# A change to a kernel

A Trainium2 kernel in raw Bass. Each change is traced through the code before it is run; then its result is given, and at the end why.

## The inputs

From the reference program:

~~~python
kernel_name = 'mk_sandwich_d1_jaxref_r4_043234'
_drawn_inputs = setup_inputs
def setup_inputs(seed: int=0):
    np.random.seed(seed)
    _w = jnp.asarray
    def _L0_attn_setup():
        import jax, jax.numpy as jnp
        import numpy as np
        D_MODEL = 256
        N_HEADS = 32
        HEAD_DIM = D_MODEL // N_HEADS
        EPS = 1e-05
        key = jax.random.key(seed)
        ks = jax.random.split(key, 6)
        B, S = (2, 512)
        scale = 1.0 / np.sqrt(D_MODEL)
        return {'x': jax.random.normal(ks[0], (B, S, D_MODEL), dtype=jnp.float32), 'Wqkv_w': jax.random.normal(ks[1], (3 * D_MODEL, D_MODEL), dtype=jnp.float32) * scale, 'Wqkv_b': jax.random.normal(ks[2], (3 * D_MODEL,), dtype=jnp.float32) * 0.01, 'gn_w': jnp.ones((D_MODEL,), dtype=jnp.float32), 'gn_b': jnp.zeros((D_MODEL,), dtype=jnp.float32), 'out_w': jax.random.normal(ks[3], (D_MODEL, D_MODEL), dtype=jnp.float32) * scale, 'out_b': jax.random.normal(ks[4], (D_MODEL,), dtype=jnp.float32) * 0.01}
    _L0_attn_in = _L0_attn_setup()
    def _L0_ffn_setup():
        import jax, jax.numpy as jnp
        import numpy as np
        TOP_K = 2
        def _ffn(x, gw, uw, dw):
            return jax.nn.silu(x @ gw.T) * (x @ uw.T) @ dw.T
        key = jax.random.key(seed)
        ks = jax.random.split(key, 8)
        w = lambda k, shape: jax.random.normal(k, shape, jnp.float32) * 0.02
        return dict(x=jax.random.normal(ks[0], (4, 512, 256), jnp.float32), gate_w=w(ks[1], (8, 256)), expert_gate=w(ks[2], (8, 704, 256)), expert_up=w(ks[3], (8, 704, 256)), expert_down=w(ks[4], (8, 256, 704)), shared_gate=w(ks[5], (704, 256)), shared_up=w(ks[6], (704, 256)), shared_down=w(ks[7], (256, 704)))
    _L0_ffn_in = _L0_ffn_setup()
    _d = {'L0_attn_x': _L0_attn_in['x'], 'L0_attn_Wqkv_w': _L0_attn_in['Wqkv_w'], 'L0_attn_Wqkv_b': _L0_attn_in['Wqkv_b'], 'L0_attn_gn_w': _L0_attn_in['gn_w'], 'L0_attn_gn_b': _L0_attn_in['gn_b'], 'L0_attn_out_w': _L0_attn_in['out_w'], 'L0_attn_out_b': _L0_attn_in['out_b'], 'L0_ffn_gate_w': _L0_ffn_in['gate_w'], 'L0_ffn_expert_gate': _L0_ffn_in['expert_gate'], 'L0_ffn_expert_up': _L0_ffn_in['expert_up'], 'L0_ffn_expert_down': _L0_ffn_in['expert_down'], 'L0_ffn_shared_gate': _L0_ffn_in['shared_gate'], 'L0_ffn_shared_up': _L0_ffn_in['shared_up'], 'L0_ffn_shared_down': _L0_ffn_in['shared_down']}
    _x0 = _d['L0_attn_x']
    _d['L0_attn_x'] = jax.random.normal(jax.random.fold_in(jax.random.key(seed), 1), (8, 512, 256), dtype=_x0.dtype)
    del _x0
    return _d
def setup_inputs(seed=0):
    import zlib
    import numpy as np
    out = dict(_drawn_inputs(seed))
    spreads = {'L0_attn_gn_w': (1.0, 0.2), 'L0_attn_gn_b': (0.0, 0.1)}
    factors = {}
    for name, (base, spread) in spreads.items():
        noise = np.random.default_rng([zlib.crc32(name.encode()), seed]).standard_normal(out[name].shape)
        drawn = base * np.exp(spread * noise) if base else spread * noise
        out[name] = jnp.asarray(drawn.astype(out[name].dtype))
    for name, factor in factors.items():
        out[name] = (out[name] * factor).astype(out[name].dtype)
    return out
~~~

## The kernel

This version passes the check below. Parts that the changes do not touch are left out, as marked.

~~~python
from contextlib import ExitStack
import concourse.bass as bass
from concourse import mybir
F32 = mybir.dt.float32
F16 = mybir.dt.float16
I32 = mybir.dt.int32
BF16 = mybir.dt.bfloat16
ALU = mybir.AluOpType
ACT = mybir.ActivationFunctionType
AX = mybir.AxisListType
P = 128
B, S, D = 8, 512, 256
HD = 8
TOK = B * S
NT = S // P
KD = D // P
E = 8
F = 704
FC = 6
GU = 2 * F
GJ = GU // P
TW = 256
TT = TW // P
NTILE = 2 * TOK // TW + E - 1
NCOL = NTILE * TT
NTB = TOK // P
EPS = 1e-5
X_SCALE = 2.0 ** 11
SLOT_GU = 2 * KD * GU
SLOT_DN = FC * 2 * D
NSLOT = E + 1
NPRE = 7
ORDER = [("ctx",), ("G", 0), ("ctx_out",), ("G", 1), ("channel_stats",), ("H", 0), ("group_mean",), ("G", 2), ("H", 1), ("D", 0),
# ... lines 34 to 40 left out
START = [(-1, "busy", 9), (-1, "ln1_stats"), (-1, "busy", 1), (-1, "ln1_apply"), (-1, "turn1"), (-1, "busy", 8), (-1, "turn1_out"), (-1, "q"), (-1, "q_out"), (-1, "kv", 0),
# ... lines 42 to 49 left out
PE_FIRST, PE_SECOND = tuple(range(B)), (0, B - 1)
def turned_before(b, by_pe):
    n = sum(c < b for c in by_pe)
    return n, b - n
FIRST_HALF = ("ln1_stats", "ln1_apply", "turn1", "turn1_out", "q", "q_out", "kv", "kv_out", "state", "state_out")
PART_B = ((0, B - 1), (B - 1, B))
PART = tuple((NT * lo, NT * hi) for lo, hi in PART_B)
LAST_ORDER = [("ctx",), ("G", 0), ("ctx_out",), ("G", 1), ("channel_stats",), ("H", 0), ("group_mean",), ("H", 1), ("G", 2), ("group_var",),
         ("G", 3), ("H", 2), ("G", 4), ("ctx_norm",), ("H", 3), ("H", 4), ("out",), ("route_probs", 0), ("G", 5), ("lno_stats",),
         ("D", 0), ("G", 6), ("H", 5), ("G", 7), ("D", 1), ("D", 2), ("lno_apply",), ("G", 8), ("route_norm", 0), ("route_top1", 0), ("D", 3), ("H", 6),
         ("x2",), ("H", 7), ("D", 4), ("H", 8), ("D", 5), ("ln2_apply",), ("route_top2", 0), ("H", 9), ("D", 6), ("G", 9), ("D", 7),
         ("turn2",), ("G", 10), ("xhl",), ("H", 10), ("rows2",), ("G", 11), ("D", 8), ("logits",), ("H", 11), ("route_slots", 0), ("D", 9), ("logits_out",),
         ("D", 10), ("route_probs", 1), ("D", 11), ("route_weights", 0), ("route_positions", 0)]
TAIL = [("G", 0), ("H", 0), ("one_lo", 0), ("route_norm", 1), ("G", 1), ("route_top1", 1), ("G", 2), ("H", 1), ("D", 0), ("route_top2", 1), ("G", 3),
        ("H", 2), ("D", 1), ("route_slots", 1), ("one_lo", 1), ("route_weights", 1), ("G", 4), ("H", 3), ("D", 2), ("route_positions", 1), ("one_hi", 0),
        ("G", 5), ("H", 4), ("D", 3), ("one_lo", 2), ("one_lo", 3), ("invert", 0), ("invert", 1), ("G", 6), ("H", 5), ("D", 4), ("one_lo", 4), ("one_lo", 5),
        ("G", 7), ("H", 6), ("D", 5), ("invert", 2), ("invert", 3), ("one_lo", 6), ("one_lo", 7), ("one_hi", 1), ("G", 8), ("H", 7),
        ("invert", 4), ("invert", 5), ("invert", 6), ("invert", 7), ("route_indices", 0), ("D", 6), ("G", 9), ("H", 8), ("D", 7), ("route_counts",), ("G", 10),
        ("H", 9), ("D", 8), ("G", 11), ("H", 10), ("D", 9), ("H", 11), ("D", 10), ("D", 11), ("route_segments",), ("route_order",)]
PREP_AT = ((1, 4, 6, 8, 10, 19, 21, 23, 24, 26), (25, 27, 29, 30, 32, 33, 35, 37, 38, 39))
PREP_STEPS = (("max", 0), ("max", 1), ("max", 2), ("diag", 0), ("spread", 0), ("scale", 0), ("prep", 0), ("prep", 1), ("prep", 2), ("prep", 3))
LATE = {divmod(at, FC): (step[0], s, step[1]) for s in range(NPRE, NSLOT) for at, step in zip(PREP_AT[s - NPRE], PREP_STEPS)}
HOT_AT = (3, 5, 7, 9, 11, 13, 15, 17)
LATE |= {divmod(at, FC): ("one_hi", 0, g) for g, at in enumerate(HOT_AT)}
LATE |= {(0, 2): ("table", 0, 0)}
LATE |= {divmod(HOT_AT[-1] + 3, FC): ("indices", 0, 0)}
INVERT_AT = {divmod(at + 2, FC): g for g, at in enumerate(HOT_AT)}
GROUP = 4
DONE = [min(GROUP * b + 11, NTILE) for b in range(B)]
CTX, GMEAN, GVAR, OUT, TURN1, QU, TURN2, STATE, LOGIT = 0, 2, 3, 4, 6, 8, 14, 16, 17
KV_USES = [10, 11, 12, 13]
BANK = {CTX: 0, CTX + 1: 1, GMEAN: 2, GVAR: 3, OUT: 0, OUT + 1: 1, TURN1: 2, TURN1 + 1: 3, QU: 2, QU + 1: 3,
        10: 0, 11: 1, 12: 2, 13: 3, TURN2: 0, TURN2 + 1: 1, STATE: 2, LOGIT: 3}
USES_FIRST = [TURN1, TURN1 + 1, QU, QU + 1] + KV_USES + [STATE]
USES_SECOND = [CTX, CTX + 1, GMEAN, GVAR, OUT, OUT + 1, TURN2, TURN2 + 1, LOGIT]
TERMS = [(k, hw, hx) for k in range(KD) for hw, hx in ((0, 0), (0, 1), (1, 0))]
USES = {"ctx": (CTX, CTX + 1), "group_mean": (GMEAN,), "group_var": (GVAR,), "out": (OUT, OUT + 1), "turn1": (TURN1, TURN1 + 1), "q": (QU, QU + 1),
        "turn2": (TURN2, TURN2 + 1), "state": (STATE,), "logits": (LOGIT,)}
PROGRAM = [(step[0], step[1:]) for step in START]
PROGRAM += [(b, step) for b in range(1, B - 1) for step in ORDER if b < NPRE or not step[0].startswith("prep")]
PROGRAM += [(B - 1, step) for step in LAST_ORDER]
BANK_USES = [(b, n) for b, step in PROGRAM if not (step[0] == "turn1" and b + 1 not in PE_FIRST or step[0] == "turn2" and b not in PE_SECOND) for n in ((KV_USES[step[1]],) if step[0] == "kv" else USES.get(step[0], ()))]
def build(nc, x_in, gu_in, dn_in, wqkv_in, wout_in, cols_in, out):
    xf = x_in.rearrange("b s d -> (b s) d")
    of = out.rearrange("b s d -> (b s) d")
    with ExitStack() as ctx:
        def sb(name, cols, dt=F32, parts=P):
            return ctx.enter_context(nc.sbuf_tensor(name, [parts, cols], dt))
        def sem(name):
            return ctx.enter_context(nc.semaphore(name))
        xn2_d = nc.dram_tensor("xn2_d", (TOK, D + E), F32, kind="Internal").ap()
        x2_d = nc.dram_tensor("x2_d", (TOK, D), F32, kind="Internal").ap()
        acc_d = nc.dram_tensor("acc_d", (TOK + TT * P, D), F32, kind="Internal").ap()
# ... lines 103 to 119 left out
        NB = 6
# ... lines 121 to 175 left out
        LAST = len(PART) - 1
        def part_of(a, n, per=E):
            return a[:, PART[n][0] * per:PART[n][1] * per]
        OHB = NT
        OHG = NTB // OHB
        STATIC = E * TT
        REST = NCOL - STATIC
# ... lines 183 to 198 left out
        ps = [ctx.enter_context(nc.psum_tensor(f"ps{i}", [P, 512], F32)) for i in range(8)]
# ... lines 200 to 268 left out
        y_stored = sem("y_stored")
        rt_link = sem("rt_link")
        diff_made = sem("diff_made")
        exp_made = sem("exp_made")
        m_made = sem("m_made")
        counted = sem("counted")
        ranked = sem("ranked")
        rank_read = sem("rank_read")
        eid_made = sem("eid_made")
        first_hi_made = sem("first_hi_made")
        rest_hi_made = sem("rest_hi_made")
        onehot_lo_made = sem("onehot_lo_made")
        comb_made = sem("comb_made")
        comb_stored = sem("comb_stored")
        first_used = sem("first_used")
        rest_used = sem("rest_used")
        idx_made = sem("idx_made")
        idxc_made = sem("idxc_made")
        xg_loaded = [sem("xg_loaded0"), sem("xg_loaded1")]
        xt_turned = [sem("xt_turned0"), sem("xt_turned1")]
        idxs_made = sem("idxs_made")
        yw_made = sem("yw_made")
        scattered = sem("scattered")
        x2_loaded = sem("x2_loaded")
        x2_end_loaded = sem("x2_end_loaded")
        acc_loaded = sem("acc_loaded")
        acc_end_loaded = [sem("acc_end_loaded0"), sem("acc_end_loaded1")]
        order_made = sem("order_made")
        order_spread = sem("order_spread")
        last_loaded = sem("last_loaded")
        late_link = sem("late_link")
        mid_link = sem("mid_link")
        end_link = sem("end_link")
        cmb_ve = sem("cmb_ve")
        cmb_rstd = sem("cmb_rstd")
        cmb_nmr = sem("cmb_nmr")
        cmb_norm = sem("cmb_norm")
# ... lines 306 to 309 left out
        def wait(eng, s, value):
            if not (isinstance(value, int) and value <= 0):
                eng.wait_ge(s, value)
        def slot_gu(slot, h, k, j, n=1):
            return wgu[:, bass.ds(slot * SLOT_GU + ((h * KD + k) * GJ + j) * P, n * P)]
        def slot_dn(slot, c, h):
            return wdn[:, bass.ds(slot * SLOT_DN + (h * FC + c) * D, D)]
        def piece_of(slot, h, n):
            if n < KD:
                at = slot * SLOT_GU + (h * KD + n) * GU
                return wgu[:, at:at + GU]
            at = slot * SLOT_DN + (h * FC + (n - KD) * FC // 2) * D
            return wdn[:, at:at + FC // 2 * D]
        def staged(gu, dn, n):
            return gu[:, n * GU:(n + 1) * GU] if n < KD else dn[:, (n - KD) * FC // 2 * D:(n - KD + 1) * FC // 2 * D]
        def scale_of(slot, n, lo=0, hi=P):
            return sc[lo:hi, bass.ds(slot * 4 + n, 1)]
        def x1_ready(eng, b):
            n, m = turned_before(b, PE_FIRST)
            if b in PE_FIRST:
                eng.wait_ge(xq_lo, KD * (n + 1))
            else:
                eng.wait_ge(x1_turned, 16 * NT * (m + 1))
        def x2_count(b):
            n, m = turned_before(b, PE_SECOND)
            return (xhl_made, KD * (n + 1)) if b in PE_SECOND else (x2_turned, 16 * NT * (m + 1))
        def x2_ready(eng, b):
            eng.wait_ge(*x2_count(b))
        def passed(eng):
            eng.sem_inc(wait_passed, 1)
        READ = {LOGIT: (logits_made, 1, 1), STATE: (state_made, 1, 1), GMEAN: (gmean_made, 1, 1), GVAR: (gvar_made, 1, 1)}
# ... lines 341 to 343 left out
        def rank_bank(n):
            return max_ps[:, 2 * P + E * PART[n][0]:2 * P + E * PART[n][1]]
        def inverted(n):
            return (att_ps[1][:, 0:STATIC], att_ps[3][:, 2 * P:2 * P + REST])[n]
        def y_bank(u, tt):
            return y_ps[u][:, tt * D:(tt + 1) * D]
        def att_bank(n):
            return att_ps[BANK[n]]
# ... lines 352 to 364 left out
        def use_done(eng, b, n):
            eng.wait_ge(att_done, BANK_USES.index((b, n)) + 1)
        NG = 4
        block = ctx.enter_context(nc.Block())
        @block.sync
        def _(sp):
            def load_x(b):
                sp.dma_start(xn, xf[bass.ds(b * S, S), :].rearrange("(t p) d -> p t d", p=P)).then_inc(x_loaded, 16)
            load_x(0)
            sp.dma_start(colg[:, 0:KD * E + 12], cols_in).then_inc(gate_loaded, 16)
            sp.dma_start(early, wqkv_in.rearrange("p (k c) -> p k c", k=KD)).then_inc(wqkv_staged, 16)
            sp.dma_start(attw[:, 1536:2048], wout_in).then_inc(setup_loaded, 16)
            def load_stage(s, gu, dn):
                sp.dma_start(gu, gu_in[s]).then_inc(stage_loaded, 16)
                sp.dma_start(dn, dn_in[s]).then_inc(stage_loaded, 16)
            def stage_slot(s):
                sp.wait_ge(prep_lo, s * NG)
                load_stage(s, stg_gu, stg_dn)
            def turn1(b):
                sp.wait_ge(rows1_made, turned_before(b, PE_FIRST)[1] + 1)
                use_done(sp, b - 2, KV_USES[NT - 1])
                for t in range(NT):
                    sp.dma_start_transpose(xq.rearrange("p h k s -> p (h k) s")[:, :, t * P:(t + 1) * P],
                                           rows1[:, t].rearrange("p h d -> p (h d)")).then_inc(x1_turned, 16)
            def turn2(b):
                sp.wait_ge(rows2_made, b + 1)
                if b > 1:
                    sp.wait_ge(gu_done, 2 * FC * (b - 1))
                for t in range(NT):
                    sp.dma_start_transpose(xhl_v[b % 2].rearrange("p h k s -> p (h k) s")[:, :, t * P:(t + 1) * P],
                                           rows2[:, t].rearrange("p h d -> p (h d)")).then_inc(x2_turned, 16)
            def batch(b):
                if b > 0:
                    sp.wait_ge(rows2_made, b)
                    if b - 1 in PE_SECOND:
                        use_done(sp, b - 1, TURN2 + 1)
                sp.dma_start(xres, xf[bass.ds(b * S, S), :].rearrange("(t p) d -> p t d", p=P)).then_inc(xres_loaded, 16)
                if b < B - 1 and b + 1 not in PE_FIRST:
                    turn1(b + 1)
                sp.wait_ge(x2_made, b + 1)
                sp.dma_start(x2_d[bass.ds(b * S, S), :].rearrange("(t p) d -> p t d", p=P), xres).then_inc(x2_stored, 16)
                if not isinstance(b, int) or b > 0:
                    store_shared(2 * b - 2)
                if b in PE_SECOND:
                    sp.wait_ge(rows2_made, b + 1)
                else:
                    turn2(b)
                sp.dma_start(xn2_d[bass.ds(b * S, S), 0:D].rearrange("(t p) d -> p t d", p=P),
                             rows2.rearrange("p t h d -> p t (h d)").bitcast(F32)).then_inc(xn2_stored, 16)
                if not isinstance(b, int) or b < B - 1:
                    if not isinstance(b, int) or b < B - 2:
                        use_done(sp, b, STATE)
                        load_x(b + 2)
                    if b < NPRE:
                        stage_slot(b + 1)
                if not isinstance(b, int) or b > 0:
                    store_shared(2 * b - 1)
            def store_shared(t):
                sp.wait_ge(y_made, (t + 3) * TT)
                sp.dma_start(acc_d[bass.ds(t * TW, TW), :].rearrange("(t p) d -> p t d", p=P),
                             ysb[:, :].rearrange("p (t d) -> p t d", t=TT)).then_inc(y_stored, 16)
            load_stage(0, stg_gu, stg_dn)
# ... lines 427 to 431 left out
            sp.wait_ge(x2_stored, B * 16)
            sp.wait_ge(xn2_stored, B * 16)
            sp.wait_ge(rows2_made, B)
            x2_ready(sp, B - 1)
            def store_comb(n):
                sp.wait_ge(comb_made, n + 1)
                lo, hi = PART[n]
                sp.dma_start(xn2_d[lo * P:hi * P, D:D + E].rearrange("(t p) e -> p t e", p=P),
                             part_of(r_t, n).rearrange("p (t e) -> p t e", e=E)).then_inc(comb_stored, 16)
            store_comb(0)
            store_comb(LAST)
            store_shared(2 * B - 2)
            for s in range(NPRE + 1, E):
                stage_slot(s)
            def batch_rows(src, n):
                return src[n * S:(n + 1) * S, :].rearrange("(p t) d -> p t d", t=NT)
            def turn_x(i):
                r = i % 2
                sp.wait_ge(xg_loaded[r], 16 * (i + 2 - r))
                sp.wait_ge(gu_done, FC * (2 * B - 2 if i < 2 else 2 * B + i - 1))
                for t in range(TT):
                    sp.dma_start_transpose(xt16[:, r].rearrange("p h k s -> p (h k) s")[:, :, t * P:(t + 1) * P],
                                           xg[:, r, t, 0:D].bitcast(F16)).then_inc(xt_turned[r], 16)
            def load_mid(b):
                if b > 0:
                    sp.wait_ge(out_stored, 16 * b)
                sp.dma_start(x2_mid, batch_rows(x2_d, b)).then_inc(x2_loaded, 16)
                sp.wait_ge(scattered, 16 * TT * DONE[b])
                sp.dma_start(y_mid, batch_rows(acc_d, b)).then_inc(acc_loaded, 16)
            def store_mid(b):
                sp.wait_ge(out_made, b + 1)
                sp.dma_start(batch_rows(of, b), x2_mid).then_inc(out_stored, 16)
            for i in range(NTILE):
                if i == 5:
                    sp.wait_ge(rest_used, OHG)
                    sp.dma_start(last_gu, gu_in[E]).then_inc(last_loaded, 16)
                    sp.dma_start(last_dn, dn_in[E]).then_inc(last_loaded, 16)
                turn_x(i)
                if i == 1:
                    store_shared(2 * B - 1)
# ... lines 472 to 488 left out
        def _(pool):
# ... lines 490 to 496 left out
            g.iota(iota_i, pattern=[[1, P]], base=0, channel_multiplier=0).then_inc(link_p, 1)
            pool.wait_ge(link_p, 7)
            g.affine_select(out=ident[:, :], in_=ident[:, :], compare_op=ALU.not_equal, fill=1.0, base=0,
                            pattern=[[-1, P]], channel_multiplier=1).then_inc(const_made, 1)
# ... lines 501 to 503 left out
            g.affine_select(out=m3, in_=m3, compare_op=ALU.is_ge, fill=0.0, base=0,
                            pattern=[[-HD, P // HD], [0, HD]], channel_multiplier=1).then_inc(link_p, 1)
            pool.wait_ge(link_p, 8)
            g.affine_select(out=m3, in_=m3, compare_op=ALU.is_ge, fill=0.0, base=HD - 1,
                            pattern=[[HD, P // HD], [0, HD]], channel_multiplier=-1).then_inc(const_made, 1)
# ... lines 509 to 511 left out
            g.iota(posi[:, E:2 * E], pattern=[[TOK, E]], base=0, channel_multiplier=0).then_inc(link_p, 1)
            pool.wait_ge(link_p, 11)
            g.tensor_copy(tokf[:, :], lohi_i[:, 0:NTB]).then_inc(const_made, 1)
            g.tensor_copy(rev[:, :], posi[:, 0:E]).then_inc(const_made, 1)
            g.tensor_copy(row_i[:, 0:1], lohi_i[:, 0:1]).then_inc(const_made, 1)
            def route_constants():
                g.tensor_copy(expert_at, posi[:, E:2 * E]).then_inc(const_made, 1)
                pool.wait_ge(const_made, 2)
                g.tensor_copy(upper16, upper[:, :]).then_inc(const_made, 1)
            def root(n, b, cols):
                pool.wait_ge(ve_made[n], b + 1)
                g.tensor_tensor(rstd[n][:, 0:cols], ve[n][:, 0:cols], mhalf[:, 0:cols], ALU.pow).then_inc(rstd_made[n], 1)
            def make_pick():
                g.memset(pick_f, 1.0).then_inc(pick_link, 1)
                pool.wait_ge(pick_link, 1)
                g.affine_select(out=pick_f, in_=pick_f, compare_op=ALU.is_ge, fill=0.0, base=0,
                                pattern=[[-3, NB], [0, P]], channel_multiplier=1).then_inc(pick_link, 1)
                pool.wait_ge(pick_link, 2)
                root(LN1, 0, NT)
                pool.wait_ge(xn_made, 1)
                g.affine_select(out=pick_f, in_=pick_f, compare_op=ALU.is_ge, fill=0.0, base=2,
                                pattern=[[3, NB], [0, P]], channel_multiplier=-1).then_inc(pick_link, 1)
                pool.wait_ge(pick_link, 3)
                g.tensor_copy(bias_blocks, pick_f.rearrange("p n m -> p (n m)")).then_inc(pick_made, 1)
            for b, step in PROGRAM:
                if step[0] == "ln1_stats":
                    if b < 0:
                        make_pick()
                    else:
                        root(LN1, b + 1, NT)
                    if b < 0:
                        route_constants()
                if step[0] == "ctx_norm":
                    root(GN, b, KD)
                if step[0] == "lno_stats":
                    root(LNO, b, NT)
                if step[0] == "x2":
                    root(LN2, b, NT)
            pool.wait_ge(idx_made, 2)
            pool.wait_ge(xn2_stored, B * 16)
            pool.wait_ge(comb_stored, 16 * len(PART))
            def gather_x(i, r, first):
                if not first:
                    pool.wait_ge(xt_turned[r], 16 * (i - r))
                    pool.wait_ge(yw_made, i - 1)
                    pool.wait_ge(xg_loaded[r], 16 * (i - r))
                rows = idx[:, i * TT:(i + 1) * TT] if first else idxc[:, 2 * r:2 * r + 2]
                if not first:
                    g.tensor_copy(rows, idx[:, bass.ds(i * TT, TT)]).then_inc(idxc_made, 1)
                    pool.wait_ge(idxc_made, i - 1)
                    passed(pool)
                for t in range(TT):
                    g.indirect_dma_start(xg[:, r, t, :], None, xn2_d[:, :],
                                         bass.IndirectOffsetOnAxis(ap=rows[:, t:t + 1], axis=0)).then_inc(xg_loaded[r], 16)
            def scatter(i, last=False):
                rows = idx_s[:, i * TT:(i + 1) * TT] if last else idxc[:, 4:6]
                pool.wait_ge(y_made, (2 * B + i + 3) * TT)
                wait(pool, scattered, 16 * TT * i)
                if not last:
                    g.tensor_copy(rows, idx_s[:, bass.ds(i * TT, TT)]).then_inc(idxs_made, 1)
                    pool.wait_ge(idxs_made, i + 1)
                    passed(pool)
                for t in range(TT):
                    g.indirect_dma_start(acc_d, bass.IndirectOffsetOnAxis(ap=rows[:, t:t + 1], axis=0), ysb[:, t * D:(t + 1) * D], None,
                                         compute_op=ALU.add).then_inc(scattered, 16)
            def mid_root(b):
                pool.wait_ge(cmb_ve, b + 1)
                g.tensor_tensor(rstd[0][:, :], ve[0][:, :], mhalf[:, :], ALU.pow).then_inc(cmb_rstd, 1)
            gather_x(0, 0, True)
            gather_x(1, 1, True)
            pool.wait_ge(y_stored, 16 * (2 * B + 1))
            pool.wait_ge(spare_rows, 16)
            gather_x(2, 0, False)
            for i in range(E + GROUP):
                if i + 3 == E:
                    pool.wait_ge(idx_made, 4)
                gather_x(i + 3, (i + 1) % 2, False)
                scatter(i)
            with pool.Fori(0, B - 2) as b:
                for j in range(GROUP):
                    i = GROUP * b + E + GROUP + j
# ... lines 593 to 600 left out
            for h in range(2):
                pool.wait_ge(cmb_ve, B + h)
                g.tensor_tensor(rstd[1 + h][:, 0:2], ve[1 + h][:, 0:2], mhalf[:, 0:2], ALU.pow).then_inc(cmb_rstd, 1)
        @block.scalar
        def _(act):
# ... lines 606 to 615 left out
            def weight_hi(lo, hi):
                a.activation(wqkvT[:, 0, :, lo:hi], early[:, :, lo:hi], ACT.Copy, scale=colv[:, 12:13]).then_inc(w_hi_made, 1)
            def gate_up(t, c, slot):
                q = t * FC + c
                act.wait_ge(gu_done, q + 1)
                passed(act)
                if c < FC - 1:
                    a.activation(silu[:, c % 2 * TW:(c % 2 + 1) * TW], gu_ps[c % 2][:, 0:TW], ACT.Silu,
                                 scale=scale_of(slot, 0)).then_inc(silu_made, 1)
                else:
                    a.activation(silu[64:P, TW:2 * TW], gu_ps[1][0:64, 0:TW], ACT.Silu,
                                 scale=scale_of(slot, 0, 0, 64)).then_inc(silu_made, 1)
            def hidden_hi(t, c):
                q = t * FC + c
                act.wait_ge(h_made, q + 3)
                act.wait_ge(dn_done, q + 1)
                h = hf[:, c % 2 * TW:(c % 2 + 1) * TW]
                o = hT[:, c * 2 * TW:c * 2 * TW + TW]
                if c < FC - 1:
                    a.copy(o, h).then_inc(hi_made, 1)
                else:
                    a.copy(o[0:64], h[64:P])
                    a.copy(o[64:P], h[64:P]).then_inc(hi_made, 1)
            def y_out(t, u, slot, routed=None):
                act.wait_ge(dn_done, FC + (t + 1) * FC)
                if routed is None:
                    act.wait_ge(y_stored, 16 * (t + 1))
                else:
                    wait(act, scattered, 16 * TT * routed)
                    act.wait_ge(yw_made, routed + 1)
                passed(act)
                for tt in range(TT):
                    by = scale_of(slot, 2) if routed is None else yw[:, TT * u + tt:TT * u + tt + 1]
                    ins = a.activation(ysb[:, tt * D:(tt + 1) * D], y_bank(u, tt), ACT.Copy, scale=by)
                    ins.then_inc(y_made, 1)
            def ffn_step(kind, n, t0, slot):
                t, c = t0 + n // FC, n % FC
                if kind == "H":
                    gate_up(t, c, slot)
                    if n > 0:
                        hidden_hi(t0 + (n - 1) // FC, (n - 1) % FC)
                    if n == 2 * FC - 1:
                        hidden_hi(t, c)
                elif kind == "D" and c == FC - 1:
                    y_out(t, 0, slot)
            def prep(s, n, gu, dn):
                act.wait_ge(scale_made, s + 1)
                if s == NPRE and n == KD:
                    act.wait_ge(comb_stored, 16 * len(PART))
                wait(act, prep_lo, s * NG)
                a.activation(piece_of(s, 0, n), staged(gu, dn, n), ACT.Copy, scale=pw[:, 4 + n // KD:5 + n // KD]).then_inc(prep_hi, 1)
            def route_probs(n):
                act.wait_ge(diff_made, n + 1)
                a.activation(part_of(r_p, n), part_of(r_t, n), ACT.Exp).then_inc(exp_made, 1)
            for b, step in PROGRAM:
# ... lines 671 to 725 left out
                if kind == "logits_out":
                    use_done(act, b, LOGIT)
                    a.activation(logits[:, bass.ds(b * NT * E, NT * E)], att_bank(LOGIT)[:, 0:NT * E], ACT.Copy, scale=colv[:, 15:16]).then_inc(logits_made, 1)
            for step in TAIL:
                if step[0] in "GDH":
                    ffn_step(step[0], step[1], 2 * B - 2, 0)
            def lay_out(i, c):
                kind, s, n = LATE.get((i, c), ("", 0, 0)) if isinstance(i, int) else ("", 0, 0)
                if kind == "prep":
                    prep(s, n, *((stg_gu, stg_dn) if s < E else (last_gu, last_dn)))
            def mid(b, n, c):
                if b is not None and n == 2 and c >= 2:
                    if c == 2:
                        act.wait_ge(cmb_nmr, b + 1)
                        passed(act)
                    row = y_mid[:, c - 2, :]
                    ins = a.activation(row, row, ACT.Identity, bias=cmb_shift[0][:, c - 2:c - 1], scale=rstd[0][:, c - 2:c - 1])
                    if c == FC - 1:
                        ins.then_inc(cmb_norm, 1)
            def routed(i, r, slot, before, b=None, n=0, out_at=3):
                t = 2 * B + i
                gate_up(t, 0, slot)
                if before is not None:
                    hidden_hi(t - 1, 5)
                lay_out(i, 0)
                for c in range(1, FC):
                    gate_up(t, c, slot)
                    hidden_hi(t, c - 1)
                    lay_out(i, c)
                    if c == out_at and before is not None:
                        if isinstance(i, int) and i == 1:
                            act.wait_ge(y_stored, 16 * (2 * B + 1))
                        y_out(t - 1, 1 - r, before, i - 1)
                    mid(b, n, c)
            def expert_of(i):
                if isinstance(i, int) and i == E:
                    act.wait_ge(eid_made, 1)
                return act.value_load(eid[0:1, bass.ds(i, 1)], min_val=1, max_val=E)
            act.wait_ge(gu_done, FC * 2 * B)
            for i in range(E + GROUP):
# ... lines 766 to 783 left out
        def _(pe):
# ... lines 785 to 788 left out
            def gate_up(t, c, slot, x, x_sem, x_count):
                q = t * FC + c
                if c == 0:
                    pe.wait_ge(x_sem, x_count)
                pe.wait_ge(h_made, q + 1)
                halves = ((c, 0), (5 + c, TW)) if c < FC - 1 else ((GJ - 1, 0),)
                for j, at in halves:
                    o = gu_ps[c % 2][:, at:at + TW]
                    for n, (k, hw, hx) in enumerate(TERMS):
                        ins = te.matmul(o, slot_gu(slot, hw, k, j), x(hx, k), start=(n == 0), stop=(n == len(TERMS) - 1))
                ins.then_inc(gu_done, 1)
# ... lines 800 to 805 left out
                    def h(hl):
                        at = (c * 2 + hl) * TW + tt * P
                        return hT[:, at:at + P]
# ... lines 809 to 813 left out
            def ffn_step(kind, n, t0, b):
                t, c = t0 + n // FC, n % FC
                if kind == "G":
                    u = n // FC
                    if t == 0 and c == 0:
                        pe.wait_ge(prep_lo, NG)
                    gate_up(t, c, 0, lambda h, k: xhl_v[t // 2 % 2][:, h, k, u * TW:(u + 1) * TW], *x2_count(t // 2))
                elif kind == "D":
                    down(t, 0, c, 0)
            def spread(s):
                if s < 0:
                    pe.wait_ge(squares_summed, 2)
                    te.matmul(max_ps[:, 0:2], ones[:, :], mx[:, 0:2], start=True, stop=True).then_inc(max_spread, 1)
                    return
                pe.wait_ge(diag_made, s + 1)
                wait(pe, max_read, s + 1)
                wait(pe, rank_read, ranks_taken[0])
                spreads[0] += 1
                te.matmul(max_ps[:, 0:2 * P], ones16[:, :], diag[:, :], start=True, stop=True).then_inc(max_spread, 1)
            def each(a, n):
                return a.rearrange("p (o e) -> p o e", o=1).to_broadcast([P, n, E])
# ... lines 835 to 848 left out
            def invert(n, g):
                pe.wait_ge(onehot_lo_made, g + 1)
                if n == 0:
                    pe.wait_ge(first_hi_made, 1 if OHB * g < PART[0][1] else 2)
                else:
                    pe.wait_ge(rest_hi_made, g + 1)
                for h in range(OHB):
                    for m in range(2):
                        hi = oh_first[:, m, OHB * g + h, :] if n == 0 else oh_rest[g % 2][:, m, h, :]
                        ins = te.matmul(inverted(n), oh_lo[g][:, m, h, :], hi, start=(g == 0 and h == 0 and m == 0), stop=(g == OHG - 1 and h == OHB - 1 and m == 1))
                ins.then_inc(rest_used if n else first_used, 1)
            def turn(b, n, rows, made, count):
                pe.wait_ge(made, count)
                for k in range(KD):
                    bank_ready(pe, b, n + k)
                    for t in range(NT):
                        ins = te.transpose(att_bank(n + k)[:, t * P:(t + 1) * P], rows[:, t, k * P:(k + 1) * P], ident[:, :])
                    ins.then_inc(att_done, 1)
            def keep_busy(n):
                cols = ones16[:, :].rearrange("p (o m) -> p o m", o=1).to_broadcast([P, 4, P])
                for _ in range(n):
                    te.matmul(gu_ps[1][:, :].rearrange("p (o m) -> p o m", o=4), ones16[:, :], cols, start=True, stop=True)
            for b, step in PROGRAM:
# ... lines 872 to 874 left out
                if kind == "busy":
                    keep_busy(step[1])
                if kind == "ln1_stats" and b < 0:
                    spread(-1)
# ... lines 879 to 886 left out
                if kind == "q":
                    x1_ready(pe, b + 1)
                    if isinstance(b, int) and b < 0:
                        pe.wait_ge(w_lo_made, 1)
                        pe.wait_ge(setup_loaded, 16)
# ... lines 892 to 948 left out
                            ins = te.matmul(att_bank(LOGIT)[:, t * E:(t + 1) * E], xhl_v[b % 2][:, hx, k, t * P:(t + 1) * P], gate16[:, g:g + E],
                                            start=(n == 0), stop=(n == len(TERMS) - 1))
                    ins.then_inc(att_done, 1)
            for step in TAIL:
                kind = step[0]
                if kind in "GDH":
                    ffn_step(kind, step[1], 2 * B - 2, B)
                if kind == "route_slots":
                    ranks(step[1])
                if kind == "route_counts":
                    pe.wait_ge(logits_made, B)
                    for b in range(B):
                        ins = te.matmul(att_ps[3][:, E * b:B * E].rearrange("p (t e) -> p t e", e=E), ones16[:, :], each(bsum16[:, E * b:E * b + E], B - b),
                                        start=(b == 0), stop=(b == B - 1))
                    ins.then_inc(counted, 1)
                if kind == "invert":
                    invert(0, step[1])
            pe.wait_ge(h_made, FC * 2 * B + 1)
            keep_busy(6)
            def routed(i, r, slot, before, later=None):
                t = 2 * B + i
                def gu(c):
                    kind, s, n = LATE.get((i, c), ("", 0, 0)) if isinstance(i, int) else ("", 0, 0)
                    if c == 0 and isinstance(i, int) and i < E:
                        pe.wait_ge(prep_lo, NG * (max(i + 1, NPRE - 1) + 1))
                    gate_up(t, c, slot, lambda h, k: xt16[:, r, h, k, :], xt_turned[r], 16 * (i + 2 - r))
                    if kind == "spread":
                        spread(s)
                    if isinstance(i, int) and (i, c) == (0, 0):
                        pe.wait_ge(order_made, 1)
                        te.matmul(att_ps[2][:, 0:NCOL], ones[:, :], picked, start=True, stop=True).then_inc(order_spread, 1)
                    if isinstance(i, int) and (i, c) in INVERT_AT:
                        invert(1, INVERT_AT[i, c])
                gu(0)
                if before is not None:
                    down(t - 1, 1 - r, 3, before)
                gu(1)
                if before is not None:
                    down(t - 1, 1 - r, 4, before)
                gu(2)
                if before is not None:
                    down(t - 1, 1 - r, 5, before)
                after = later() if later else None
                gu(3)
                down(t, r, 0, slot, 2 if isinstance(i, int) and i == 0 else 1)
                gu(4)
                down(t, r, 1, slot)
                gu(5)
                down(t, r, 2, slot)
                return after
            def expert_of(i):
                if isinstance(i, int) and i == E:
                    pe.wait_ge(eid_made, 1)
                return pe.value_load(eid[0:1, bass.ds(i, 1)], min_val=1, max_val=E)
            slot_before, slot_next = pe.alloc_register("slot_before"), pe.alloc_register("slot_next")
            for i in range(E - 1):
# ... lines 1005 to 1025 left out
        def _(dve):
# ... lines 1027 to 1048 left out
                def bl(ins):
                    ins.then_inc(bias_link, 1)
                    bias_links[0] += 1
                    dve.wait_ge(bias_link, bias_links[0])
# ... lines 1053 to 1064 left out
            def spread_bias():
                dve.wait_ge(pick_made, 1)
                dve.wait_ge(bias_turned, 1)
                blocks = bias_blocks[0:3 * NB].rearrange("p (n m) -> p n m", n=NB)
                rows = max_ps[0:3 * NB, 2 * P:3 * P].rearrange("p (o m) -> p o m", o=1).to_broadcast([3 * NB, NB, P])
                v.tensor_tensor(blocks, rows, blocks, ALU.mult).then_inc(bias_made, 1)
            def weight_lo(n, lo, hi):
                dve.wait_ge(w_hi_made, n + 1)
                v.scalar_tensor_tensor(out=wqkvT[:, 1, :, lo:hi], in0=early[:, :, lo:hi], scalar=colv[:, 12:13], in1=wqkvT[:, 0, :, lo:hi],
                                       op0=ALU.mult, op1=ALU.subtract).then_inc(w_lo_made, 1)
            def gate_halves():
                v.tensor_scalar(gate16[:, 0:KD * E], gateT, colv[:, 14:15], None, ALU.mult).then_inc(gate_made, 1)
                dve.wait_ge(gate_made, 1)
                v.scalar_tensor_tensor(out=gate16[:, KD * E:], in0=gateT, scalar=colv[:, 14:15], in1=gate16[:, 0:KD * E],
                                       op0=ALU.mult, op1=ALU.subtract).then_inc(gate_made, 1)
                dve.wait_ge(setup_loaded, 16)
            links = [0]
            def linked(ins):
                ins.then_inc(link_v, 1)
                links[0] += 1
                dve.wait_ge(link_v, links[0])
            def stats(src, b, n):
                for t in range(NT):
                    ins = v.bn_stats(st6[n][:, 6 * t:6 * t + 6], src(t))
                linked(ins)
                for t in range(NT):
                    ins = v.bn_aggr(mv[n][:, 2 * t:2 * t + 2], st6[n][:, 6 * t:6 * t + 6])
                linked(ins)
                v.tensor_scalar(ve[n][:, :], mv[n].rearrange("p (t s) -> p t s", s=2)[:, :, 1], EPS, None, ALU.add).then_inc(ve_made[n], 1)
            def normalise(rows, n):
                for t in range(NT):
                    ins = v.tensor_scalar(rows[:, t, :], rows[:, t, :], mv[n][:, 2 * t:2 * t + 1], rstd[n][:, t:t + 1], ALU.subtract, ALU.mult)
                return ins
            def gate_up(t, c, slot):
                q = t * FC + c
                dve.wait_ge(silu_made, q + 1)
                dve.wait_ge(lo_made, q + 1)
                lo = 0 if c < FC - 1 else 64
                up = gu_ps[c % 2][:, TW:2 * TW] if c < FC - 1 else gu_ps[1][64:P, 0:TW]
                v.scalar_tensor_tensor(out=hf[lo:P, c % 2 * TW:(c % 2 + 1) * TW], in0=up, scalar=scale_of(slot, 1, lo, P),
                                       in1=silu[lo:P, c % 2 * TW:(c % 2 + 1) * TW], op0=ALU.mult, op1=ALU.mult).then_inc(h_made, 1)
            def hidden_lo(t, c):
                q = t * FC + c
                dve.wait_ge(hi_made, q + 1)
                h = hf[:, c % 2 * TW:(c % 2 + 1) * TW]
                hi = hT[:, c * 2 * TW:c * 2 * TW + TW]
                if c < FC - 1:
                    lo = hT[:, c * 2 * TW + TW:(c + 1) * 2 * TW]
                    v.tensor_tensor(lo, h, hi, ALU.subtract).then_inc(lo_made, 1)
                else:
                    v.tensor_tensor(hi[64:P], h[64:P], hi[64:P], ALU.subtract).then_inc(lo_made, 1)
            def ffn_step(kind, n, t0, slot):
                if kind == "H":
                    gate_up(t0 + n // FC, n % FC, slot)
                    if n > 0:
                        hidden_lo(t0 + (n - 1) // FC, (n - 1) % FC)
                    if n == 2 * FC - 1:
                        hidden_lo(t0 + n // FC, n % FC)
            def prep_max(s, n, gu, dn):
                if s < E:
                    dve.wait_ge(stage_loaded, 32 * (s + 1))
                else:
                    dve.wait_ge(last_loaded, 32)
                part = staged(gu, dn, n) if n < KD else dn
                v.tensor_reduce(mx[:, n:n + 1], part, AX.X, ALU.max, apply_absolute_value=True).then_inc(mx_made, 1)
            def prep_diag(s):
                dve.wait_ge(mx_made, 3 * s + 3)
                dve.wait_ge(max_spread, s + 1)
                v.tensor_scalar(diag[:, 0:P], ident[:, :], mx[:, 0:1], None, ALU.mult).then_inc(diag_half, 1)
                v.tensor_scalar(diag[:, P:2 * P], ident[:, :], mx[:, 2:3], None, ALU.mult)
                dve.wait_ge(diag_half, s + 1)
                v.scalar_tensor_tensor(out=diag[:, 0:P], in0=ident[:, :], scalar=mx[:, 1:2], in1=diag[:, 0:P], op0=ALU.mult, op1=ALU.max).then_inc(diag_made, 1)
# ... lines 1137 to 1149 left out
            def prep(s, n, gu, dn):
                dve.wait_ge(prep_hi, s * NG + n + 1)
                v.scalar_tensor_tensor(out=piece_of(s, 1, n), in0=staged(gu, dn, n), scalar=pw[:, 4 + n // KD:5 + n // KD], in1=piece_of(s, 0, n),
                                       op0=ALU.mult, op1=ALU.subtract).then_inc(prep_lo, 1)
            rlinks = [0]
            def rl(ins):
                ins.then_inc(rt_link, 1)
                rlinks[0] += 1
                dve.wait_ge(rt_link, rlinks[0])
            def te8(a):
                return a.rearrange("p (t e) -> p t e", e=E)
            def by_tile(a):
                return a.rearrange("p (t o) -> p t o", o=1).to_broadcast([P, a.shape[-1], E])
# ... lines 1163 to 1170 left out
                def first_of(dst, top):
                    rl(v.tensor_reduce(top, te8(pr), AX.X, ALU.max))
                    rl(v.tensor_tensor(te8(xx), te8(pr), by_tile(top), ALU.is_equal))
                    rl(v.tensor_tensor(te8(xx), te8(xx), rev_b, ALU.mult))
                    rl(v.tensor_reduce(mr, te8(xx), AX.X, ALU.max))
                    rl(v.tensor_tensor(te8(dst), rev_b, by_tile(mr), ALU.is_equal))
# ... lines 1177 to 1219 left out
                    def both(a):
                        return a.rearrange("p (m t) -> p m t", m=2)[:, :, t0:t1]
# ... lines 1222 to 1226 left out
            def one_hi(dst, lo, hi, c0, c1, made):
                shape = [P, 2, hi - lo, c1 - c0]
                h4 = hif16.rearrange("p (m j o) -> p m j o", m=2, o=1)[:, :, lo:hi, :].to_broadcast(shape)
                c4 = col16[:, c0:c1].rearrange("p (a b c) -> p a b c", a=1, b=1).to_broadcast(shape)
                t4 = tok16[:, lo:hi].rearrange("p (a j o) -> p a j o", a=1, o=1).to_broadcast(shape)
                rl(v.tensor_tensor(dst, h4, c4, ALU.is_equal))
                v.tensor_tensor(dst, dst, t4, ALU.mult).then_inc(made, 1)
            def one_lo(g):
                shape = [P, 2, OHB, P]
                l4 = lo16.rearrange("p (m j o) -> p m j o", m=2, o=1)[:, :, OHB * g:OHB * (g + 1), :].to_broadcast(shape)
                i4 = iota16[:, :].rearrange("p (a b c) -> p a b c", a=1, b=1).to_broadcast(shape)
                v.tensor_tensor(oh_lo[g], l4, i4, ALU.is_equal).then_inc(onehot_lo_made, 1)
# ... lines 1239 to 1331 left out
                    def out_row(t):
                        if t % 2 == 0:
                            use_done(dve, b, OUT + t // 2)
                        return att_bank(OUT + t // 2)[:, t % 2 * D:(t % 2 + 1) * D]
# ... lines 1336 to 1404 left out
            def route_table():
                dve.wait_ge(order_spread, 1)
                c3 = col16.rearrange("p (i h) -> p i h", h=TT)
                for h in range(TT):
                    v.tensor_scalar(c3[:, E:, h], att_ps[2][:, E:NTILE], float(TT), float(h), ALU.mult, ALU.add)
                rl(v.tensor_scalar(eid[:, :], att_ps[2][:, NTILE:NCOL], 1.0, float(E), ALU.add, ALU.min))
                dve.sem_inc(eid_made, 1)
            late_links = [0]
            def ll(ins):
                ins.then_inc(late_link, 1)
                late_links[0] += 1
                dve.wait_ge(late_link, late_links[0])
            def lay_out(i, c):
                kind, s, n = LATE.get((i, c), ("", 0, 0)) if isinstance(i, int) else ("", 0, 0)
                stage = (stg_gu, stg_dn) if s < E else (last_gu, last_dn)
                if kind == "max":
# ... lines 1421 to 1425 left out
                if kind == "prep":
                    prep(s, n, *stage)
                if kind == "table":
                    route_table()
                if kind == "one_hi":
# ... lines 1431 to 1434 left out
            def ml(ins, b, n):
                ins.then_inc(mid_link, 1)
                dve.wait_ge(mid_link, 2 * b + n)
                passed(dve)
            def row_stats(rows, at, lo, hi):
                for t in range(lo, hi):
                    ins = v.bn_stats(st6[at][:, 6 * t:6 * t + 6], rows[:, t, :])
                return ins
            def row_means(at, n):
                for t in range(n):
                    ins = v.bn_aggr(mv[at][:, 2 * t:2 * t + 2], st6[at][:, 6 * t:6 * t + 6])
                return ins
            def row_var(at, n):
                v.tensor_scalar(ve[at][:, 0:n], mv[at].rearrange("p (t s) -> p t s", s=2)[:, 0:n, 1], EPS, None, ALU.add).then_inc(cmb_ve, 1)
            def row_shift(at, n):
                v.scalar_tensor_tensor(out=cmb_shift[at][:, 0:n], in0=mv[at].rearrange("p (t s) -> p t s", s=2)[:, 0:n, 0], scalar=-1.0,
                                       in1=rstd[at][:, 0:n], op0=ALU.mult, op1=ALU.mult).then_inc(cmb_nmr, 1)
# ... lines 1452 to 1477 left out
            def routed(i, r, slot, before, b=None, n=0):
                t = 2 * B + i
                gate_up(t, 0, slot)
                dve.wait_ge(y_made, (t + 1) * TT)
                passed(dve)
                v.tensor_scalar(yw[:, TT * r:TT * (r + 1)], xg[:, r, :, bass.ds(slot + (D - 1), 1)].rearrange("p t o -> p (t o)"), scale_of(slot, 2), None,
                                ALU.mult).then_inc(yw_made, 1)
                if before:
                    hidden_lo(t - 1, 5)
                lay_out(i, 0)
                for c in range(1, FC):
                    gate_up(t, c, slot)
                    hidden_lo(t, c - 1)
                    lay_out(i, c)
                    mid(b, n, c)
            def expert_of(i):
                return dve.value_load(eid[0:1, bass.ds(i, 1)], min_val=1, max_val=E)
            for i in range(E + GROUP):
                routed(i, i % 2, i + 1 if i < E else expert_of(i), i > 0)
# ... lines 1497 to 1508 left out
            def el(ins):
                ins.then_inc(end_link, 1)
                end_links[0] += 1
                dve.wait_ge(end_link, end_links[0])
# ... lines 1513 to 1525 left out
def _laid_out(inputs):
    import numpy as _np
    def f32(name):
        return _np.asarray(inputs[name])
    def gate_up(g, u):
        g, u = (w.T.reshape(KD, P, F) for w in (g, u))
        n5 = 5 * P
        w = _np.concatenate([g[:, :, :n5], u[:, :, :n5], g[:, :, n5:], u[:, :, n5:]], axis=2)
        return w.transpose(1, 0, 2).reshape(P, KD * GU)
    def down(d):
        w = d.T
        w = _np.concatenate([w, w[5 * P:]], axis=0)
        return w.reshape(FC, P, D).transpose(1, 0, 2).reshape(P, FC * D)
    def by_partition(w):
        return w.T.reshape(KD, P, -1).transpose(1, 0, 2).reshape(P, -1)
# ... lines 1541 to 1553 left out
def kernel(**inputs):
# ... lines 1555 to 1559 left out
    for name, a in _laid_out(inputs).items():
        a = _np.ascontiguousarray(a)
        arrays[f"in_{name}"] = a
        args.append(nc.dram_tensor(f"in_{name}", a.shape, mybir.dt.from_np(a.dtype), kind="ExternalInput").ap())
    args.append(nc.dram_tensor("out_x", (B, S, D), F32, kind="ExternalOutput").ap())
# ... lines 1565 to 1568 left out
~~~

## The check

Each version is built for the chip and then run in the instruction-level simulator with its race detector on. The run must end, and the outputs must be finite and agree with the reference within bounds. A version can fail by a data race, a semaphore race, a deadlock, NaN or inf, wrong values, a read of memory that it has not written, or a refusal by the build. The simulator fills memory that was never written with NaN and refuses most reads of bytes that still belong to an earlier tile. The race detector takes semaphore waits and drains, with what follows from them, as order. Queue order serves between TensorE's matmuls and transposes, except in the row-tile case below; on another engine it does not order a compute instruction's write after an earlier compute instruction's read, whatever the distance. It also counts as data races, when nothing orders them, two engines on one PSUM bank and 32-partition quadrant, reads included; two matmuls from different row tiles of one tiling mode into one bank and quadrant; and two Pool instructions in which different Q7 cores both read or both write the same 16 partitions, the cores being counted from each operand's start partition. A wait on an engine's compute instruction covers its earlier compute instructions. Most reads of SBUF or PSUM bytes last written under another tensor's name are refused, padding included.

## Change 1, to the kernel above

~~~diff
--- before.py
+++ after.py
@@ -69,9 +69,9 @@
 PREP_AT = ((1, 4, 6, 8, 10, 19, 21, 23, 24, 26), (25, 27, 29, 30, 32, 33, 35, 37, 38, 39))
 PREP_STEPS = (("max", 0), ("max", 1), ("max", 2), ("diag", 0), ("spread", 0), ("scale", 0), ("prep", 0), ("prep", 1), ("prep", 2), ("prep", 3))
 LATE = {divmod(at, FC): (step[0], s, step[1]) for s in range(NPRE, NSLOT) for at, step in zip(PREP_AT[s - NPRE], PREP_STEPS)}
-HOT_AT = (3, 5, 7, 9, 11, 13, 15, 17)
+HOT_AT = (5, 7, 9, 11, 12, 13, 15, 17)
 LATE |= {divmod(at, FC): ("one_hi", 0, g) for g, at in enumerate(HOT_AT)}
-LATE |= {(0, 2): ("table", 0, 0)}
+LATE |= {(0, 3): ("table", 0, 0)}
 LATE |= {divmod(HOT_AT[-1] + 3, FC): ("indices", 0, 0)}
 INVERT_AT = {divmod(at + 2, FC): g for g, at in enumerate(HOT_AT)}
 GROUP = 4
@@ -284,7 +284,7 @@
         rest_used = sem("rest_used")
         idx_made = sem("idx_made")
         idxc_made = sem("idxc_made")
-        xg_loaded = [sem("xg_loaded0"), sem("xg_loaded1")]
+        xg_loaded = [[sem("xg_loaded00"), sem("xg_loaded01")], [sem("xg_loaded10"), sem("xg_loaded11")]]
         xt_turned = [sem("xt_turned0"), sem("xt_turned1")]
         idxs_made = sem("idxs_made")
         yw_made = sem("yw_made")
@@ -447,9 +447,9 @@
                 return src[n * S:(n + 1) * S, :].rearrange("(p t) d -> p t d", t=NT)
             def turn_x(i):
                 r = i % 2
-                sp.wait_ge(xg_loaded[r], 16 * (i + 2 - r))
                 sp.wait_ge(gu_done, FC * (2 * B - 2 if i < 2 else 2 * B + i - 1))
                 for t in range(TT):
+                    sp.wait_ge(xg_loaded[r][t], 8 * (i + 2 - r))
                     sp.dma_start_transpose(xt16[:, r].rearrange("p h k s -> p (h k) s")[:, :, t * P:(t + 1) * P],
                                            xg[:, r, t, 0:D].bitcast(F16)).then_inc(xt_turned[r], 16)
             def load_mid(b):
@@ -554,7 +554,8 @@
                 if not first:
                     pool.wait_ge(xt_turned[r], 16 * (i - r))
                     pool.wait_ge(yw_made, i - 1)
-                    pool.wait_ge(xg_loaded[r], 16 * (i - r))
+                    for t in range(TT):
+                        pool.wait_ge(xg_loaded[r][t], 8 * (i - r))
                 rows = idx[:, i * TT:(i + 1) * TT] if first else idxc[:, 2 * r:2 * r + 2]
                 if not first:
                     g.tensor_copy(rows, idx[:, bass.ds(i * TT, TT)]).then_inc(idxc_made, 1)
@@ -562,7 +563,7 @@
                     passed(pool)
                 for t in range(TT):
                     g.indirect_dma_start(xg[:, r, t, :], None, xn2_d[:, :],
-                                         bass.IndirectOffsetOnAxis(ap=rows[:, t:t + 1], axis=0)).then_inc(xg_loaded[r], 16)
+                                         bass.IndirectOffsetOnAxis(ap=rows[:, t:t + 1], axis=0)).then_inc(xg_loaded[r][t], 16)
             def scatter(i, last=False):
                 rows = idx_s[:, i * TT:(i + 1) * TT] if last else idxc[:, 4:6]
                 pool.wait_ge(y_made, (2 * B + i + 3) * TT)
@@ -964,7 +965,7 @@
                 if kind == "invert":
                     invert(0, step[1])
             pe.wait_ge(h_made, FC * 2 * B + 1)
-            keep_busy(6)
+            keep_busy(4)
             def routed(i, r, slot, before, later=None):
                 t = 2 * B + i
                 def gu(c):
@@ -974,7 +975,7 @@
                     gate_up(t, c, slot, lambda h, k: xt16[:, r, h, k, :], xt_turned[r], 16 * (i + 2 - r))
                     if kind == "spread":
                         spread(s)
-                    if isinstance(i, int) and (i, c) == (0, 0):
+                    if isinstance(i, int) and (i, c) == (0, 1):
                         pe.wait_ge(order_made, 1)
                         te.matmul(att_ps[2][:, 0:NCOL], ones[:, :], picked, start=True, stop=True).then_inc(order_spread, 1)
                     if isinstance(i, int) and (i, c) in INVERT_AT:
~~~

### Trace

1. Hunks in order.
 - `HOT_AT` goes from (3,5,7,9,11,13,15,17) to (5,7,9,11,12,13,15,17). For g=0 to 4 this moves the `one_hi` keys of `LATE` and the positions in `INVERT_AT`, touching `oh_rest[g%2]`, `rest_hi_made`, `rest_used` and `inverted(1)` in `att_ps[3]`.
 - `("table",0,0)` moves from (0,2) to (0,3): `col16`, `eid`, a read of `att_ps[2]`.
 - `xg_loaded` becomes four semaphores, indexed [r][t].
 - `turn_x` waits per t, with factor 8, after the `gu_done` wait.
 - `gather_x` waits on both semaphores with factor 8, and its increments go to [r][t].
 - `keep_busy(6)` becomes `keep_busy(4)`: writes to `gu_ps[1]`.
 - The `order_spread` matmul moves from (0,0) to (0,1): `att_ps[2]`, `picked`.

2. Do the `LATE` keys collide? The dictionary merge would silently drop a step. PREP_AT holds 1,4,6,8,10,19,21,23,24,26 and 25,27,29,30,32,33,35,37,38,39. HOT is 5,7,9,11,12,13,15,17, table is 3, and indices is 17+3=20. All are distinct, so every prep step survives. `INVERT_AT` positions are 7,9,11,13,14,15,17,19, also distinct, and all eight g remain. Position 12 is (2,0), and the Vector `routed` calls `lay_out(i, 0)`, so it is reached. Position 14 is (2,2), covered by `gu(2)`. Closed.

3. Does `one_hi` still read finished `col16` columns? `route_table` writes `c3[:, E:, h]` and then runs `rl(v.tensor_scalar(eid...))`, which waits on its own increment; that wait covers the two earlier writes. It sits at position 3 and the first `one_hi` at 5, so the order table-then-one_hi is kept. The columns written start at E*TT=16, which is STATIC, so the static one-hots' columns are untouched.

4. Can the table wait deadlock? The Vector engine waits `order_spread` at (0,3). TensorE issues that matmul inside `gu(1)` of i=0, after `gate_up(t,1)`. That `gate_up` needs `h_made` q+1. `hidden_hi` waits `h_made` q+3 for chunk q, so the count starts two ahead and TensorE needs chunk q-2 only: here the last static chunk, q=95. `order_made` belongs to the `route_order` step, the last entry of TAIL; its Vector body is left out, but the old code waited on it one chunk earlier. Neither side needs position 3 first, so no cycle forms.

5. Does delaying the matmul expose `picked` or `att_ps[2]`? Vector work added between the old wait at (0,2) and the new one at (0,3) is chunk 3's `gate_up` and `hidden_lo(t,2)`, which write `hf` and `hT`; the `max` step at position 1 already preceded the old wait. Nothing new is written through routing scratch before the wait. `att_ps[2]` is read only after `order_spread`; `invert(1,...)` writes `att_ps[3]`. The table therefore reads a completed bank.

6. Does the compressed stretch 11,12,13 break the two-deep `oh_rest`? The Vector lines of the `one_hi` case are left out (1431-1434); a slot's reuse for g needs `invert(1,g-2)`.
 - g=2, position 9: needs invert 0 at TensorE position 7.
 - g=4, position 12: needs invert 2 at position 11, issued before `gate_up` 12.
 - g=5, position 13: needs invert 3 at position 13, issued right after `gate_up` 13. The Vector engine reaches `lay_out(2,1)` only after that chunk's own `gate_up`, and invert 3 needs `rest_hi_made` 4, made at position 11.
 - g=7, position 17: needs invert 5 at 15.

 Would even a stricter wait, for invert g-1, be met? For g=5 that is invert 4 at position 14: TensorE `gate_up` 14 needs chunk 12's product, already made, the interposed `down(t-1,...,4)` needs chunk 10's halves, already made, and invert 4 needs `rest_hi_made` 5 from position 12. It advances too.

7. In the other direction, TensorE invert g at HOT[g]+2 waits `rest_hi_made` g+1, produced at Vector position HOT[g]. The Vector engine needs `hidden_lo` of HOT[g]-1, hence `hi_made`, hence `dn_done` for the chunk six earlier than that. TensorE has issued that `down` by then, since by `gu(3)` it has issued `down(t-1, ..., 5)`. No cycle. The last invert stays at 19, before indices at 20, so `rest_used` 8 for the load at i==5 is unaffected.

8. Semaphore counts. Each `xg_loaded[r][t]` gains 16 per tile of parity r.
 - i=0, r=0: wait 8*2=16; i=1, r=1: 8*2=16.
 - i=2: 32; i=3: 32.
 - i=38, the last (NTILE=39): 8*40=320, after 20 tiles, 320 increments.

 `gather_x(2)` waits 8*2=16 and `gather_x(3)` 8*2=16, exactly the previous tile of that parity. In the loop, `i` is an expression, and a factor of 8 in place of 16 keeps the same form; i has a fixed parity per call, so i-r is even. One DMA supplies each 16, and the Trainium skill's DMA page says only the full 16 means all the data landed; that holds.

9. Could a later increment satisfy an earlier wait? `gather_x(i)` first waits `xt_turned[r]` >= 16*(i-r): for i=2, 32, both transposes of tile 0, which were issued after the sync queue's waits. So increments 17..32 follow the wait at 16.

10. Is the early transpose of t=0 racing the t=1 gather? It reads `xg[:, r, 0, 0:D]` while the gather writes `xg[:, r, 1, :]`: disjoint bytes. Its destination `xt16[:, r]` is still guarded by the `gu_done` wait, ahead of the loop. The Vector read of both t in `yw` follows `gate_up(t,0)`, which follows `xt_turned` 16*(i+2-r), i.e. both transposes, each issued after its own gather's wait. The gather is a plain one, so the two-transposing-streams hazard does not arise. Rewriting `xg` still waits `yw_made`.

11. `keep_busy(4)`: no increment is attached, and `gu_ps[1]` is overwritten by each odd chunk's `gate_up` with `start` on its first term before any read. Its guard is unchanged: TAIL's ("D",11) already consumed chunk 95. Two fewer matmuls alter no count.

12. Two extra semaphores are small; the total is not visible, but the names are unique. No other printed line uses bare `xg_loaded[r]`.

13. Weighing: the riskiest new access is the t=0 transpose issued while t=1 is still loading; it is closed by `sp.wait_ge(xg_loaded[r][t], 8 * (i + 2 - r))`. The compressed one-hot schedule is next, closed by invert 3 preceding every TensorE dependence on g=5. Only the unseen `one_hi` wait leaves doubt. The forecast is a pass.

Verdict before the run: it passes the check (chance of passing: 92 in 100).

### Result

The version passed the check.

## Why change 1 passed

A near version deadlocked:

~~~text
DeadlockException: Deadlock detected!
simulate(): machine quiescent with 5 timeline(s) still parked — deadlock:
  Core 0: DVE waits for an instruction of its own.
  The program has branches, so an instruction said to be still to come may never run.
  Core 0: DVE is stuck at I-14340 (EventSemaphore, just before kernel.py:1134): mx_made (Sem158) is 23 and must be >= 24. DVE I-14499 (TensorReduce, kernel.py:1130) would add 1, but comes 94 instructions after this wait, on the same engine; 2 more instructions would add to it.
[cut]
~~~

From that version to this one:

~~~diff
--- before.py
+++ after.py
@@ -72,5 +72,5 @@
 HOT_AT = (5, 7, 9, 11, 12, 13, 15, 17)
 LATE |= {divmod(at, FC): ("one_hi", 0, g) for g, at in enumerate(HOT_AT)}
-LATE |= {(0, 4): ("table", 0, 0)}
+LATE |= {(0, 3): ("table", 0, 0)}
 LATE |= {divmod(HOT_AT[-1] + 3, FC): ("indices", 0, 0)}
 INVERT_AT = {divmod(at + 2, FC): g for g, at in enumerate(HOT_AT)}
@@ -976,5 +976,5 @@
                     if kind == "spread":
                         spread(s)
-                    if isinstance(i, int) and (i, c) == (0, 2):
+                    if isinstance(i, int) and (i, c) == (0, 1):
                         pe.wait_ge(order_made, 1)
                         te.matmul(att_ps[2][:, 0:NCOL], ones[:, :], picked, start=True, stop=True).then_inc(order_spread, 1)
~~~

`LATE` is one dictionary from (tile, chunk) to a single step, and `|=` replaces an entry whose key is already present, with no error. That rule comes from the code. The table step was therefore the easiest place to break.

For slot 7, `PREP_AT` places ("max", 0), ("max", 1), ("max", 2) and ("diag", 0) at positions 1, 4, 6 and 8. The near version wrote `LATE |= {(0, 4): ("table", 0, 0)}`; (0, 4) is position 4, so ("max", 1) vanished. Slots 0 to 6 give 21 increments of `mx_made`, and the two surviving maxes of slot 7 make 23. `prep_diag` waits `3 * s + 3` = 24. The message prints those values, with the Vector engine waiting for its own later instruction. Three later instructions would add to the count, which fits the three maxes of slot 8.

This version writes `LATE |= {(0, 3): ("table", 0, 0)}`. Position 3 is free, because `HOT_AT` now starts at 5 and `PREP_AT` holds 1 and 4. The other new keys, 5, 7, 9, 11, 12, 13, 15, 17 and 20, also miss all twenty prep positions.

The near version's TensorE line, `(i, c) == (0, 2)`, replaces no dictionary entry; the message does not involve it.

On a chip. No chip run of this version is shown, and a pass in the simulator leaves that open.

The trace in hindsight. Step 2 decided it: it asked whether the merge "would silently drop a step" and listed every position; recounted, all are distinct. That is exactly the near version's fault. Step 8's counts also hold: 20 even tiles give 320, the last wait.



Step 6 assumed the unprinted wait of the `one_hi` case, though it also tried a stricter one. Step 4 left the source of `order_made` to unprinted lines. Step 11 leans on the left-out `down`: the printed `h_made` wait of 97 covers products only through chunk 94, so chunk 95's read of `gu_ps[1]` is ordered there. The pass settles these doubts for the simulator only.

To carry over. When a schedule is a dictionary merged with `|=`, convert each moved key to its position and check it against every other entry; an overwritten step removes its semaphore increments, and a wait that counts them may then never be met, as where the increments still to come stand after it on the same engine.
